# Masked cross-attention followed by a routed and shared expert feed-forward layer

A Trainium2 kernel in raw Bass, and a series of changes to it. Each change is traced through the code, then its result is given.

The kernel normalises `x`, runs 16-head masked attention against `ctx_t`, adds the residual, and then runs shared and top-4 routed expert layers. The engine programs that run the pipeline loop over `NB + LAST_LAG` turns of 12 units through `attention(turn_of)`; `turn.batch(lag)` picks the batch that each stage handles, so several batches are in flight at once. One PSUM tensor of eight banks is shared by hand: banks 0 to 2 for the row maxima and later the up projection, banks 3 and 4 for scores and later the spread gates, bank 5 for the attention product and later the down projection, and banks 6 and 7 for transposes and small products. The feed-forward chunks `(n, k)` start inside the last turns through `early_chunk` and finish after the loop. Ordering between engines comes from explicit semaphores, with `then_inc` on the producer and `wait_ge` on the consumer, and `bank_free` works out the wait before a shared bank is written again.

## The inputs

The reference program's inputs, by name, type and shape:

~~~text
x: float32 [8, 256, 128]
ctx_1024: float32 [8, 256, 128]
L0_xattn_Wq: float32 [128, 128]
L0_xattn_Wk: float32 [128, 128]
L0_xattn_Wv: float32 [128, 128]
L0_xattn_Wo: float32 [128, 128]
L0_xattn_bq: float32 [128]
L0_xattn_bk: float32 [128]
L0_xattn_bv: float32 [128]
L0_xattn_bo: float32 [128]
L0_ffn_shared_up: float32 [2, 64, 128]
L0_ffn_shared_down: float32 [2, 128, 64]
L0_ffn_routed_up: float32 [16, 64, 128]
L0_ffn_routed_down: float32 [16, 128, 64]
L0_ffn_router_w: float32 [16, 128]
~~~

## The kernel

This version passes the check below. Parts that the changes do not touch are left out, as marked.

~~~python
from contextlib import ExitStack
import numpy as np
import concourse.bass as bass
from concourse import mybir
F32 = mybir.dt.float32
F32R = mybir.dt.float32r
BF16 = mybir.dt.bfloat16
U32 = mybir.dt.uint32
ALU = mybir.AluOpType
ACT = mybir.ActivationFunctionType
AX = mybir.AxisListType.X
P = 128
BANK = 512
class Turn:
    def __init__(self, at, first, batches):
        self.at, self.first, self.batches = at, first, batches
    def batch(self, lag):
        c = self.at - lag
        return None if isinstance(c, int) and not 0 <= c < self.batches else c
    def side(self, lag):
        return (self.first - lag) % 2
def count(n):
    return max(n, 0) if isinstance(n, int) else n
def xattn_moe_kernel(nc, x, ctx_t, wq_t, wk_t, wv_t, wo_t, bq, bk, bv, bo, sup_t, rup_t, sdown, rdown, router_t,
                     ident, ident_bf, future, spread, expert_no, head_rows, out):
    NB, S, E = x.shape
    T = NB * S
    H, DH = 16, 8
    QB = S // P
    G, J = 4, 4
    UNITS = 12
    NR, TOPK = router_t.shape[1], 4
    NCH = (sup_t.shape[1] + rup_t.shape[1]) // P
    NTT = T // P
    NCT = T // BANK
    PAIRS = ((0, 3), (0, 4), (0, 5), (1, 3), (1, 4), (2, 3))
    MROWS, MROW0 = 2, 96
    VW = 32
    VSTEP = VW // DH
    LAST_LAG = 4
    X_PARTS = ((0, 2), (2, 4), (4, 8), (8, 12), (12, 16))
    QK_TICK = 1
    x_v = x.rearrange("b (t p) e -> p (b t) e", p=P)
    out_v = out.rearrange("b (t p) e -> p (b t) e", p=P)
    with ExitStack() as stack:
        def sb(name, shape, dt):
            return stack.enter_context(nc.sbuf_tensor("sb_" + name, shape, dt))
        def sem(name):
            return stack.enter_context(nc.semaphore("s_" + name))
        psum = stack.enter_context(nc.psum_tensor("psum", [P, 8, BANK], F32))
        BANK_M, MB, BANK_S, SB, BANK_PV, BANK_A, BANK_B = 0, 3, 3, 2, 5, 6, 7
# ... lines 52 to 74 left out
        ones_b = sb("ones_b", [MROWS * H, S], BF16)
        x2 = sb("x2", [P, NTT, E], F32)
        xn = sb("xn", [P, NTT, E], F32)
        xn_t = sb("xn_t", [E, T], F32)
        st1 = sb("st1", [P, NTT, 6], F32)
        mv1 = sb("mv1", [P, NTT, 2], F32)
        var1 = sb("var1", [P, NTT], F32)
        rs1 = sb("rs1", [P, NTT], F32)
        halfs = sb("halfs", [P, NTT], F32)
        ctx3 = [sb(f"ctx{s}", [E, S], F32) for s in range(3)]
        qk2 = [sb(f"qk{s}", [P, 6, S], BF16) for s in range(2)]
        qk_res = sb("qk_res", [P, 2, S], F32)
        qk_op = [sb(f"qk_op{s}", [P, H, 2, S], BF16) for s in range(2)]
        q_op, k_op = [o[:, :, 0, :] for o in qk_op], [o[:, :, 1, :] for o in qk_op]
        v_op = [sb(f"v_op{s}", [P, QB, H, VW], F32) for s in range(2)]
        mx = [sb(f"mx{s}", [P, QB, H], F32) for s in range(2)]
        m_parts = [sb(f"m_parts{h}", [P, QB, P // 8, H // 2], BF16) for h in range(2)]
        m_t = [sb(f"m_t{h}", [MROWS * H // 2, S], BF16) for h in range(2)]
        probs = [sb(f"probs{g}", [P, J * S + J * P], F32) for g in range(G)]
# ... lines 94 to 121 left out
        UP_BANKS, NF = 3, 4
        DOWN_LAG = 3
# ... lines 124 to 153 left out
        stats2, rstd2, xn2_done = sem("stats2"), sem("rstd2"), sem("xn2_done")
        xn2t_ps, xn2t_read, xh_done, xl_done = sem("xn2t_ps"), sem("xn2t_read"), sem("xh_done"), sem("xl_done")
        r_ps, r_exp, r_step = sem("r_ps"), sem("r_exp"), sem("r_step")
        g_step, g_last = sem("g_step"), sem("g_last")
        gt_ps, gt_read = sem("gt_ps"), sem("gt_read")
        u_ps, gate_ps, u_gelu, hid_done = sem("u_ps"), sem("gate_ps"), sem("u_gelu"), sem("hid_done")
        hid_hi, hid_lo, d_ps, d_read, y_ps, y_done = (sem("hid_hi"), sem("hid_lo"), sem("d_ps"), sem("d_read"),
                                                      sem("y_ps"), sem("y_done"))
        out_done, unused = sem("out_done"), sem("unused")
        RSTEPS = 11
        block = stack.enter_context(nc.Block())
        def attention(turn_of):
            for i in range(NB + LAST_LAG):
                turn_of(Turn(i, i, NB))
        early_units = ((8, 9, 10), (0, 1, 2, 3, 4, 6, 8, 9, 10), tuple(range(UNITS)))
        early = {at: m for m, at in enumerate([(NB + 1 + i, t) for i, units in enumerate(early_units) for t in units])}
        def early_chunk(turn, t):
            m = early.get((turn.at, t)) if isinstance(turn.at, int) else None
            return None if m is None else divmod(m, NCH)
        def late(turn, t):
            return t + 2 if turn.at >= NB + 2 else t
        def last_scores(turn):
            return isinstance(turn.at, int) and turn.at == NB + 1
        def exp_units(turn, t):
            return [n for n in (2 * t, 2 * t + 1) if n < UNITS] if last_scores(turn) else [t]
        def sums(turn, t):
            c2, c3 = turn.batch(2), turn.batch(3)
            if last_scores(turn):
                steps = {1: [(c3, 3)], 3: [(c2, 0)], 4: [(c2, 1)], 6: [(c2, 2)], 7: [(c2, 3)]}
            elif isinstance(turn.at, int) and turn.at > NB + 1:
                steps = {}
            else:
                steps = {1: [(c3, 3)], 5: [(c2, 0)], 8: [(c2, 1)], 11: [(c2, 2)]}
            return [(c, g) for c, g in steps.get(t, []) if c is not None]
        def sums_read(turn, t):
            c2, c3 = turn.batch(2), turn.batch(3)
            if last_scores(turn):
                steps = {1: [(c3, 1)], 5: [(c2, 0)], 8: [(c2, 1)]}
            elif isinstance(turn.at, int) and turn.at > NB + 1:
                steps = {}
            else:
                steps = {1: [(c3, 1)], 9: [(c2, 0)]}
            return [(c, n) for c, n in steps.get(t, []) if c is not None]
        def pairs(queue, side, half, *which):
            heads = slice(half * H // 2, (half + 1) * H // 2)
            rows = slice(half * P // 2, (half + 1) * P // 2)
            for n in which:
                a, b = PAIRS[n]
                row = n // 2 + 64 * (n % 2)
                queue.dma_start(qk_op[side][row:row + 32:4, heads, :, :], qk2[side][rows, a:b + 1:b - a, :])\
                    .then_inc(op_in[half], 16)
        def weight_piece(turn, t, unit):
            at = UNITS * (turn.at - 3) + t - 3
            if not 0 <= at < 2 * UNITS or at % 3 != unit:
                return None
            w = NCH * P // 4
            return at // UNITS, slice(w * (at % UNITS // 3), w * (at % UNITS // 3) + w)
        def projection(turn, t, unit):
            if isinstance(turn.at, int) and turn.at < 2:
                return {(0, unit): Turn(0, 0, NB), (0, UNITS - 1): Turn(1, 1, NB)}.get((turn.at, t))
            return turn if t == unit and turn.batch(0) is not None else None
# ... lines 215 to 221 left out
        def bank_free(turn, bank, step):
            order = users[bank]
            at = [u[0] for u in order].index(step)
            for back in range(1, 3 * len(order)):
                name, lag, reader, per, which = order[(at - back) % len(order)]
                c = Turn(turn.at - (0 if back <= at else 1 + (back - at - 1) // len(order)), 0, NB).batch(lag)
                if c is not None:
                    return reader, count(per * c + which)
            return None
        @block.sync
        def _(sp):
            def load_x(q):
                tiles = slice(*X_PARTS[q])
                sp.dma_start(x2[:, tiles, :], x_v[:, tiles, :]).then_inc(x_in[q], 16)
            def load_ctx(c):
                sp.wait_ge(v_ps, count(c - 2))
                sp.dma_start(ctx3[c % 3][:, :], ctx_t[:, c * S:(c + 1) * S]).then_inc(ctx_in[c % 2], 16)
            load_x(0)
            sp.dma_start(id_f[:, :], ident).then_inc(id_in, 16)
            def operands(c, side, half):
                if c < 2:
                    sp.wait_ge(zeros_set[side], 2)
                if c == 1:
                    sp.wait_ge(m_ps, 1)
                sp.wait_ge(s_ps, count(UNITS * (c - 2) + UNITS // 2 * (half + 1)))
                sp.wait_ge(qk_hi, 2 * c + 2)
                pairs(sp, side, half, 0)
# ... lines 249 to 252 left out
            def maxima(c, side, half):
                heads = slice(half * H // 2, (half + 1) * H // 2)
                sp.wait_ge(mt_read, count(2 * c + 1 + half))
                sp.dma_start(q_op[side][MROW0:MROW0 + MROWS, heads, :], m_t[half][:, :]).then_inc(m_in[half], 16)
            def turn_of(turn):
# ... lines 258 to 294 left out
                    operands(c, turn.side(0), 0)
                c = turn.batch(1)
                if c is not None:
                    maxima(c, turn.side(1), 0)
                if turn.at == 2:
                    for dst, src in ((up_f[:, 0:P], sup_t), (up_f[:, P:NCH * P], rup_t), (dn_f[:, 0:E], sdown),
                                     (dn_f[:, E:NCH * E].rearrange("p (c h) -> p c h", h=E), rdown), (spr_b[:, :, :], spread)):
                        sp.dma_start(dst, src).then_inc(ff_in, 16)
            attention(turn_of)
            with sp.Fori(0, NCT) as n:
                sp.wait_ge(y_done, n + 2)
                sp.dma_start(out_v[:, bass.ds(n * (BANK // P), BANK // P), :], y).then_inc(out_done, 16)
            sp.wait_ge(out_done, 16 * (NCT + 1))
        @block.gpsimd
        def _(pool):
            nc.gpsimd.memset(zero[:, :], 0.0).then_inc(zero_set, 1)
            nc.gpsimd.memset(halfs[:, :], -0.5).then_inc(half_set, 1)
            def rstd_1(q):
                tiles = slice(*X_PARTS[q])
                pool.wait_ge(stats1, 2 * tiles.stop)
                nc.gpsimd.tensor_scalar(var1[:, tiles], mv1[:, tiles, 1], 1e-5, None, ALU.add).then_inc(rstd1, 1)
                pool.wait_ge(rstd1, 2 * q + 1)
                nc.gpsimd.tensor_tensor(rs1[:, tiles], var1[:, tiles], halfs[:, tiles], ALU.pow).then_inc(rstd1, 1)
            def lo_part(dst, full, high, n=slice(None)):
                return nc.gpsimd.tensor_tensor(dst[:, n], full[:, n], high[:, n].bitcast(F32), ALU.subtract)
            def select(c, t):
                g, u = divmod(t, 3)
                pool.wait_ge(s_exp, count(UNITS * c + t + 1))
                if u < 2:
                    v = probs[g][:, u * BANK:(u + 1) * BANK].rearrange("p (j q) -> p j q", j=2)[:, :, 0:P]
                else:
                    v = probs[g][:, J * S:J * S + J * P].rearrange("p (j q) -> p j q", j=J)
                nc.gpsimd.affine_select(out=v, in_=v, compare_op=ALU.is_ge, fill=0.0, base=0,
                                        pattern=[[0, v.shape[1]], [1, P]], channel_multiplier=-1).then_inc(s_mask, 1)
            def add_bo(q):
                tiles = slice(4 * q, 4 * q + 4)
                pool.wait_ge(xn_done, 4 * q + 4)
                pool.wait_ge(bo_done, 1)
                nc.gpsimd.tensor_tensor(x2[:, tiles, :], x2[:, tiles, :],
                                        bo_sb[:, :].unsqueeze(1).to_broadcast([P, 4, E]), ALU.add).then_inc(resid, 1)
            def project(turn):
                c = turn.batch(0)
                qk = qk2[turn.side(0)]
                pool.wait_ge(qk_mid, count(c + 1))
                nc.gpsimd.tensor_tensor(qk[:, 2:6:3, :], qk_res[:, :, :], qk[:, 1:5:3, :], ALU.subtract).then_inc(qk_lo, 1)
            def split_gates(c):
                pool.wait_ge(r_step, RSTEPS * (c + 1))
                nc.gpsimd.tensor_copy(g_parts[:, :, 0, :], gate[:, :, :]).then_inc(g_step, 1)
                pool.wait_ge(g_step, c + 1)
                nc.gpsimd.tensor_tensor(g_parts[:, :, 1, :], gate[:, :, :], g_parts[:, :, 0, :].bitcast(F32), ALU.subtract)\
                    .then_inc(g_last, 1)
            def turn_of(turn):
                for t in range(UNITS):
                    c = turn.batch(4)
                    if t == 0 and c is not None:
                        pool.wait_ge(stats2, count(4 * c + 4))
                        nc.gpsimd.tensor_scalar(var2[:, :], mv2[:, :, 1], 1e-5, None, ALU.add).then_inc(rstd2, 1)
                        pool.wait_ge(rstd2, count(2 * c + 1))
                        nc.gpsimd.tensor_tensor(rs2[:, :], var2[:, :], halfs[:, 0:QB], ALU.pow).then_inc(rstd2, 1)
# ... lines 354 to 405 left out
        def _(act):
# ... lines 407 to 414 left out
            def gelu(n, k):
                at = n * NCH + k
                act.wait_ge(u_ps, at + 1)
                act.wait_ge(hid_done, count(at - NF + 1))
                nc.scalar.activation(gel[buf[k]], psum[:, k % UP_BANKS, :], ACT.Gelu).then_inc(u_gelu, 1)
            def high(n, k):
                at = n * NCH + k
                act.wait_ge(hid_done, at + 1)
                act.wait_ge(d_ps, count(at - NF + 1))
                nc.scalar.copy(hid_h[buf[k]][:, :], hid[buf[k]]).then_inc(hid_hi, 1)
            def read_d(n):
                act.wait_ge(d_ps, (n + 1) * NCH)
                act.wait_ge(y_ps, n + 1)
                nc.scalar.copy(y_t, psum[:, 5, :]).then_inc(d_read, 1)
            def chunk(n, k, first):
                gelu(n, k)
                if k > 0:
                    high(n, k - 1)
                elif not first:
                    high(n - 1, NCH - 1)
                if k == DOWN_LAG - 1 and not first:
                    read_d(n - 1)
            def read_gates(c):
                act.wait_ge(gt_ps, c + 1)
                nc.scalar.copy(gate_t[:, c * S:(c + 1) * S], psum[:, BANK_A, 0:S]).then_inc(gt_read, 1)
            def read_xn(q):
                act.wait_ge(xnt_ps, q + 1)
                a, b = X_PARTS[q]
                nc.scalar.copy(xn_t[:, P * a:P * b], psum[:, xn_bank[q], 0:P * (b - a)]).then_inc(xnt_read, 1)
            def read_pv(c, n):
                act.wait_ge(pv_ps, count(G * c + 2 * n + 2))
                act.wait_ge(num_in, count(16 * c))
                act.wait_ge(den_in, count(16 * c))
                nc.scalar.copy(o_raw[:, 2 * n:2 * n + 2, :].rearrange("p g q -> p (g q)"), psum[:, BANK_PV, :])\
                    .then_inc(pv_read, 1)
            def read_maxima(c, half):
                act.wait_ge(mt_ps, count(2 * c + 1 + half))
                act.wait_ge(m_in[half], count(16 * c))
                nc.scalar.copy(m_t[half][:, :], psum[0:MROWS * H // 2, BANK_B, 0:S // 2].bitcast(BF16)).then_inc(mt_read, 1)
# ... lines 454 to 463 left out
            def turn_of(turn):
                for t in range(UNITS):
                    c = turn.batch(2)
                    for n in exp_units(turn, t) if c is not None else []:
                        g, u = divmod(n, 3)
                        act.wait_ge(s_ps, count(UNITS * c + n + 1))
                        nc.scalar.activation(probs[g][:, u * BANK:(u + 1) * BANK], psum[:, BANK_S + n % SB, :], ACT.Exp,
                                             scale=float(DH) ** -0.5).then_inc(s_exp, 1)
# ... lines 472 to 474 left out
                    if piece is not None:
                        which, cols = piece
                        act.wait_ge(ff_in, 16 * 5)
                        nc.scalar.copy((up_h, dn_h)[which][:, cols], (up_f, dn_f)[which][:, cols]).then_inc(w_hi, 1)
                    if turn.at == 5 and t in (2, 4, 7, 9):
                        if t == 2:
                            act.wait_ge(pads_set, 3)
                        cols = slice(2 * (2, 4, 7, 9).index(t), 2 * (2, 4, 7, 9).index(t) + 2)
                        nc.scalar.copy(spr[0:2 * NR, P * cols.start:P * cols.stop],
                                       spr_b[0:2 * NR, cols, :].rearrange("p c e -> p (c e)")).then_inc(spr_set, 1)
                    for c, n in sums_read(turn, t):
                        read_pv(c, n)
# ... lines 487 to 490 left out
                    if t == late(turn, 3) and c is not None:
                        act.wait_ge(xn2t_ps, count(c + 1))
                        nc.scalar.copy(xn2_t[:, :], psum[:, BANK_B, 0:S]).then_inc(xn2t_read, 1)
                        nc.scalar.copy(xh[:, bass.ds(c * S, S)], psum[:, BANK_B, 0:S]).then_inc(xh_done, 1)
                    c = turn.batch(1)
                    if t == 7 and c is not None:
# ... lines 497 to 503 left out
                        act.wait_ge(v_ps, count(c + 1))
                        act.wait_ge(pv_ps, count(G * (c - 1)))
                        if isinstance(c, int) and c < 2:
                            act.wait_ge(v_ones_set, 2)
                        nc.scalar.copy(v_op[turn.side(1)][:, :, :, 0:VW:VSTEP],
                                       psum[:, BANK_A, 0:QB * P].rearrange("p (a h d) -> p a h d", a=QB, h=H)).then_inc(v_read, 1)
                    c = turn.batch(4)
                    if t == 11 and c is not None and turn.at < NB + 2:
                        read_gates(c)
                    if (turn.at, t) == (NB + 3, 2):
                        read_gates(NB - 2)
                    if isinstance(turn.at, int) and (turn.at, t) in xn_units:
                        read_xn(xn_units[turn.at, t])
                    if (turn.at, t) == (0, 9):
                        act.wait_ge(zeros_set[0], 2)
                        act.wait_ge(qk_hi, 2)
                        pairs(act, 0, 1, 0)
                    at = early_chunk(turn, t)
                    if at == (1, 0):
# ... lines 523 to 529 left out
                    act.wait_ge(qk_lo, 1)
                    pairs(act, 0, 1, 2, 5)
            read_xn(0)
            attention(turn_of)
            for m in range(len(early), NCT * NCH):
                chunk(*divmod(m, NCH), False)
                if divmod(m, NCH) == (NCT - 2, NCH - 2):
                    read_gates(NB - 1)
            high(NCT - 1, NCH - 1)
            read_d(NCT - 1)
        @block.vector
        def _(dve):
            def gated(n, k):
                at = n * NCH + k
                dve.wait_ge(u_gelu, at + 1)
                dve.wait_ge(hid_lo, count(at - NF + 1))
                if k == 0:
                    nc.vector.tensor_copy(hid[buf[k]], gel[buf[k]]).then_inc(hid_done, 1)
                else:
                    dve.wait_ge(gate_ps, (NCH - 1) * n + k)
                    nc.vector.tensor_tensor(hid[buf[k]], gel[buf[k]], psum[:, 3 + k % 2, :], ALU.mult)\
                        .then_inc(hid_done, 1)
            def low(n, k):
                at = n * NCH + k
                dve.wait_ge(hid_hi, at + 1)
                dve.wait_ge(d_ps, count(at - NF + 1))
                nc.vector.tensor_tensor(hid_l[buf[k]][:, :], hid[buf[k]], hid_h[buf[k]][:, :].bitcast(F32),
                                        ALU.subtract).then_inc(hid_lo, 1)
            def finish(n):
                dve.wait_ge(y_ps, n + 2)
                dve.wait_ge(out_done, 16 * (n + 1))
                nc.vector.tensor_tensor(y, psum[:, BANK_B, :].rearrange("p (a e) -> p a e", e=E),
                                        x2[:, bass.ds(n * (BANK // P), BANK // P), :], ALU.add).then_inc(y_done, 1)
            def chunk(n, k, first):
                gated(n, k)
                if k > 0:
                    low(n, k - 1)
                elif not first:
                    low(n - 1, NCH - 1)
                if (n, k) == (2, 0):
                    finish(0)
                if k == DOWN_LAG + 1 and n > 1:
                    finish(n - 1)
            def stats_1(q):
                tiles = range(*X_PARTS[q])
                dve.wait_ge(x_in[q], 16)
                for a in tiles:
                    nc.vector.bn_stats(st1[:, a, :], x2[:, a, :]).then_inc(stats1, 1)
                for n, a in enumerate(tiles):
                    dve.wait_ge(stats1, 2 * tiles[0] + n + 1)
                    nc.vector.bn_aggr(mv1[:, a, :], st1[:, a, :]).then_inc(stats1, 1)
                dve.wait_ge(stats1, 2 * tiles[-1] + 2)
            def apply_1(q):
                dve.wait_ge(rstd1, 2 * q + 2)
                for a in range(*X_PARTS[q]):
                    nc.vector.tensor_scalar(xn[:, a, :], x2[:, a, :], mv1[:, a, 0:1], rs1[:, a:a + 1],
                                            ALU.subtract, ALU.mult).then_inc(xn_done, 1)
            def split_maxima(c, side, half):
# ... lines 588 to 590 left out
                if c == 0:
                    dve.wait_ge(pads_set, 2)
                dve.wait_ge(m_max, count(UNITS * c + UNITS // 2 * (half + 1)))
                dve.wait_ge(mt_ps, count(2 * c - 1 + half))
                nc.vector.tensor_scalar(high, m, -1.0, None, ALU.mult).then_inc(m_split, 1)
# ... lines 596 to 598 left out
                def after(n):
                    dve.wait_ge(r_step, count(RSTEPS * c + n))
# ... lines 601 to 637 left out
            def turn_of(turn):
                for t in range(UNITS):
# ... lines 640 to 661 left out
                    if (turn.at, t) == (1, 8):
                        dve.wait_ge(c_in, 16 * 7)
                        nc.vector.tensor_copy(bv_all[:, :], bv_sb[:, :].to_broadcast([P, P])).then_inc(bv_spread, 1)
                    p = projection(turn, t, QK_TICK + 1)
                    if p is not None:
# ... lines 667 to 675 left out
                    if t == 9 and c is not None:
                        dve.wait_ge(rden_ps, count(c + 1))
                        dve.wait_ge(num_in, count(16 * (c + 1)))
                        dve.wait_ge(o_ps, count(c))
                        nc.vector.tensor_tensor(att[:, :], psum[:, BANK_B, 0:S], num[:, :], ALU.mult).then_inc(att_done, 1)
                    c = turn.batch(3)
                    if t == 11 and c is not None:
# ... lines 683 to 685 left out
                        nc.vector.tensor_tensor(rows, psum[:, BANK_B, 0:QB * P].rearrange("p (a e) -> p a e", a=QB), rows,
                                                ALU.add).then_inc(x2_done, 1)
                        dve.wait_ge(x2_done, count(c + 1))
                        dve.wait_ge(rstd2, count(2 * c))
# ... lines 690 to 704 left out
                if turn.at == 1:
                    dve.wait_ge(bv_ps, 1)
                    nc.vector.tensor_tensor(bo_sb[:, :], bo_sb[:, :], psum[:, BANK_S, 0:E], ALU.add).then_inc(bo_done, 1)
            for side in range(2):
                nc.vector.memset(v_op[side][:, :, :, :], 1.0).then_inc(v_ones_set, 1)
            for q in range(2):
                stats_1(q)
                apply_1(q)
            attention(turn_of)
            for m in range(len(early), NCT * NCH):
                chunk(*divmod(m, NCH), False)
            low(NCT - 1, NCH - 1)
            finish(NCT - 1)
        @block.tensor
        def _(pe):
            mm = nc.tensor.matmul
            def wait_bank(turn, bank, step):
                got = bank_free(turn, bank, step)
                if got is not None:
                    pe.wait_ge(*got)
            def up(n, k):
                at = n * NCH + k
                cols = bass.ds(n * BANK, BANK)
                w = slice(P * k, P * k + P)
                pe.wait_ge(u_gelu, count(at - UP_BANKS + 1))
                mm(psum[:, k % UP_BANKS, :], up_h[:, w], xh[:, cols], start=True, stop=False)
                mm(psum[:, k % UP_BANKS, :], up_h[:, w], xl[:, cols], start=False, stop=False)
                mm(psum[:, k % UP_BANKS, :], up_l[:, w], xh[:, cols], start=False, stop=True).then_inc(u_ps, 1)
                if k > 0:
                    pe.wait_ge(hid_done, count(at - 1) if isinstance(at, int) else at - 1)
                    mm(psum[:, 3 + k % 2, :], spr[:, P * (k - 1):P * k], gate_t[:, cols], start=True, stop=True).then_inc(gate_ps, 1)
            def down(n, k):
                at = n * NCH + k
                w = slice(E * k, E * k + E)
                if k == 0:
                    pe.wait_ge(d_read, n)
                pe.wait_ge(hid_hi, at + 1)
                mm(psum[:, 5, :], dn_h[:, w], hid_h[buf[k]][:, :], start=(k == 0), stop=False)
                mm(psum[:, 5, :], dn_l[:, w], hid_h[buf[k]][:, :], start=False, stop=False)
                pe.wait_ge(hid_lo, at + 1)
                mm(psum[:, 5, :], dn_h[:, w], hid_l[buf[k]][:, :], start=False, stop=(k == NCH - 1)).then_inc(d_ps, 1)
            def transpose_y(n):
                pe.wait_ge(d_read, n + 1)
                pe.wait_ge(y_done, n + 1)
                for a in range(BANK // P):
                    last = nc.tensor.transpose(psum[:, BANK_B, P * a:P * a + P], y_t[:, P * a:P * a + P], id_f[:, :])
                last.then_inc(y_ps, 1)
            def chunk(n, k, first):
                up(n, k)
                if k >= DOWN_LAG:
                    down(n, k - DOWN_LAG)
                elif not first:
                    down(n - 1, NCH - DOWN_LAG + k)
                if n > 0 and k == (NCH - 1 if n == 1 else DOWN_LAG):
                    transpose_y(n - 1)
            def transpose_xn(q):
                a, b = X_PARTS[q]
                pe.wait_ge(xn_done, b)
                if q == 2:
                    pe.wait_ge(xnt_read, q - 1)
                if q > 2:
                    pe.wait_ge(mt_read, 2 * (q - 2))
                for n in range(b - a):
                    last = nc.tensor.transpose(psum[:, xn_bank[q], P * n:P * n + P], xn[:, a + n, :], id_f[:, :])
                last.then_inc(xnt_ps, 1)
            def max_unit(c, side, t):
                g, u = divmod(t, 3)
                if t % 6 == 0:
                    pe.wait_ge(op_in[t // 6], count(96 * (c + 1)))
                pe.wait_ge(m_max, count(UNITS * c + t - MB + 1))
                bank = psum[:, BANK_M + t % MB, :]
                if u < 2:
# ... lines 777 to 783 left out
                else:
# ... lines 785 to 787 left out
                    for n in range(J):
                        last = mm(v[:, n, :], q_op[side][0:MROW0, J * g + n, 0:P], k_op[side][0:MROW0, J * g + n, 0:P],
                                  start=False, stop=(n == J - 1), skip_group_check=True)
                last.then_inc(m_ps, 1)
            def exp_unit(c, side, t):
                g, u = divmod(t, 3)
                if t % 6 == 0:
                    pe.wait_ge(m_in[t // 6], count(16 * (c + 1)))
                pe.wait_ge(s_exp, count(UNITS * c + t - SB + 1))
                if (c, t) == (0, 0):
                    pe.wait_ge(bo_done, 1)
                bank = psum[:, BANK_S + t % SB, :]
                if u < 2:
                    for n in range(2):
                        h = J * g + 2 * u + n
                        last = mm(bank[:, S * n:S * n + S], k_op[side][:, h, 0:P], q_op[side][:, h, :], start=True, stop=True)
                else:
                    for n in range(J):
                        h = J * g + n
                        last = mm(bank[:, P * n:P * n + P], k_op[side][:, h, P:2 * P], q_op[side][:, h, P:2 * P],
                                  start=True, stop=True)
                last.then_inc(s_ps, 1)
            def pv(c, side, g):
                pe.wait_ge(s_mask, count(UNITS * c + 3 * g + 3))
                if g == 0:
                    pe.wait_ge(v_read, count(c + 1))
                if g % 2 == 0:
                    pe.wait_ge(pv_read, count(2 * c + g // 2))
                col = S * (g % 2)
                bank = psum[:, BANK_PV, :]
                for j in range(J):
                    mm(bank[32 * j:32 * j + 32, col:col + S], v_op[side][:, 0, J * g + j, :],
                       probs[g][:, S * j:S * j + S], start=True, stop=False)
                for j in range(J):
                    last = mm(bank[32 * j:32 * j + 32, col + P:col + S], v_op[side][:, 1, J * g + j, :],
                              probs[g][:, J * S + P * j:J * S + P * j + P], start=False, stop=True)
                last.then_inc(pv_ps, 1)
            def transpose_maxima(turn, c, half):
                pe.wait_ge(m_split, count(4 * c + 2 * half + 2))
                if half == 0 and turn.at in (2, 3):
                    pe.wait_ge(xnt_read, turn.at + 2)
                wait_bank(turn, BANK_B, f"max{half}")
                bank = psum[:, BANK_B, :].bitcast(BF16)
                for a in range(QB):
                    last = nc.tensor.transpose(bank[:, P * a:P * a + P],
                                               m_parts[half][:, a, :, :].rearrange("p m h -> p (m h)"), id_b[:, :])
                last.then_inc(mt_ps, 1)
            def transpose_gates(turn, c):
                pe.wait_ge(g_last, c + 1)
                wait_bank(turn, BANK_A, "gates")
                for a in range(QB):
                    last = nc.tensor.transpose(psum[:, BANK_A, P * a:P * a + P],
                                               g_parts[:, a, :, :].rearrange("p n r -> p (n r)").bitcast(F32), id_f[:, :])
                last.then_inc(gt_ps, 1)
            def project(turn):
                c = turn.batch(0)
                pe.wait_ge(ctx_in[c % 2], 16 * (c // 2 + 1))
                wait_bank(turn, BANK_A, "qk")
                mm(psum[:, BANK_A, S:2 * S], wk_sb[:, :], ctx3[c % 3][:, :], start=True, stop=True)
                if isinstance(c, int):
                    pe.wait_ge(xnt_read, c + 1 if c < 2 else c // 2 + 2)
                mm(psum[:, BANK_A, 0:S], wq_sb[:, :], xn_t[:, bass.ds(c * S, S)], start=True, stop=True).then_inc(qk_ps, 1)
            def turn_of(turn):
                for t in range(UNITS):
                    c = turn.batch(1)
                    if c is not None:
                        max_unit(c, turn.side(1), t)
                    c = turn.batch(2)
                    if c is not None:
                        for n in exp_units(turn, t):
                            exp_unit(c, turn.side(2), n)
                        if t == 0:
                            transpose_maxima(turn, c, 1)
                    for c, g in sums(turn, t):
                        pv(c, turn.side(3 if g == 3 and not (last_scores(turn) and t > 1) else 2), g)
                    p = projection(turn, t, QK_TICK)
                    if p is not None:
                        project(p)
                    c = turn.batch(4)
                    if t == late(turn, 3) and c is not None:
                        pe.wait_ge(xn2_done, count(QB * (c + 1)))
                        wait_bank(turn, BANK_B, "xn2")
                        for a in range(QB):
                            last = nc.tensor.transpose(psum[:, BANK_B, P * a:P * a + P], xn2[:, a, :], id_f[:, :])
                        last.then_inc(xn2t_ps, 1)
                    if t == late(turn, 5) and c is not None:
                        pe.wait_ge(xn2t_read, count(c + 1))
                        wait_bank(turn, BANK_A, "router")
                        for a in range(QB):
                            last = mm(psum[:, BANK_A, NR * a:NR * a + NR], xn2_t[:, P * a:P * a + P], rw_sb[:, :],
                                      start=True, stop=True)
                        last.then_inc(r_ps, 1)
                    c = turn.batch(1)
                    if t == 7 and c is not None:
                        transpose_maxima(turn, c, 0)
                    if t == 9 and c is not None:
# ... lines 884 to 886 left out
                        for a in range(QB):
                            last = mm(psum[:, BANK_A, P * a:P * a + P], ctx3[c % 3][:, P * a:P * a + P], wv_sb[:, :],
                                      start=True, stop=True)
                        last.then_inc(v_ps, 1)
                    c = turn.batch(3)
                    if t == 9 and c is not None:
                        pe.wait_ge(rden_in, count(16 * (c + 1)))
                        wait_bank(turn, BANK_B, "rden")
                        mm(psum[:, BANK_B, 0:S], hrow[:, :], rden_h[:, :], start=True, stop=True).then_inc(rden_ps, 1)
                    if t == 11 and c is not None:
                        pe.wait_ge(att_done, count(c + 1))
                        wait_bank(turn, BANK_B, "o")
                        for a in range(QB):
                            last = mm(psum[:, BANK_B, P * a:P * a + P], att[:, P * a:P * a + P], wo_sb[:, :],
                                      start=True, stop=True)
                        last.then_inc(o_ps, 1)
                    c = turn.batch(4)
                    if t == 11 and c is not None and turn.at < NB + 2:
                        transpose_gates(turn, c)
                    if (turn.at, t) == (NB + 3, 2):
                        transpose_gates(Turn(NB + 2, NB + 2, NB), NB - 2)
                    if isinstance(turn.at, int) and (turn.at, t) in xn_units:
                        transpose_xn(xn_units[turn.at, t])
                    at = early_chunk(turn, t)
                    if at == (0, 0):
                        pe.wait_ge(w_lo, 8)
                        pe.wait_ge(spr_set, 4)
                        pe.wait_ge(ff_in, 16 * 5)
                        pe.wait_ge(xl_done, BANK // S)
                        pe.wait_ge(gt_read, BANK // S + 1)
                        pe.wait_ge(m_max, UNITS * NB)
                        pe.wait_ge(s_exp, UNITS * NB)
                    if at == (0, 1):
                        pe.wait_ge(pv_read, 2 * NB)
                    if at == (1, NCH - 1):
                        pe.wait_ge(xh_done, NB)
                    if at == (2, 0):
                        pe.wait_ge(xl_done, 3 * BANK // S)
                        pe.wait_ge(gt_read, 3 * BANK // S + 1)
                    if at == (1, 0):
                        pe.wait_ge(xl_done, 2 * BANK // S)
                        pe.wait_ge(gt_read, 2 * BANK // S + 1)
                    if at is not None:
                        chunk(*at, at[0] == 0)
                if not isinstance(turn.at, int):
                    return
                if turn.at == 0:
                    pe.wait_ge(mask_in, 32)
                if turn.at == 1:
                    pe.wait_ge(bv_spread, 1)
                    mm(psum[:, BANK_S, 0:E], bv_all[:, :], wo_sb[:, :], start=True, stop=True).then_inc(bv_ps, 1)
                    pe.wait_ge(ones_in, 32)
                    pe.wait_ge(xnt_read, 3)
            pe.sem_inc(y_ps, 1)
            pe.sem_inc(y_done, 1)
            pe.sem_inc(out_done, 16)
            pe.wait_ge(id_in, 16)
            transpose_xn(0)
            pe.wait_ge(w_in, 64)
            attention(turn_of)
            for m in range(len(early), NCT * NCH):
                if divmod(m, NCH) == (NCT - 1, 0):
                    pe.wait_ge(xl_done, NB)
                    pe.wait_ge(gt_read, NB + 1)
                chunk(*divmod(m, NCH), False)
                if divmod(m, NCH) == (NCT - 2, NCH - 2):
                    transpose_gates(Turn(NB + 3, NB + 3, NB), NB - 1)
            for k in range(NCH - DOWN_LAG, NCH):
                down(NCT - 1, k)
            transpose_y(NCT - 1)
def kernel(x, ctx_1024, L0_xattn_Wq, L0_xattn_Wk, L0_xattn_Wv, L0_xattn_Wo, L0_xattn_bq, L0_xattn_bk, L0_xattn_bv,
           L0_xattn_bo, L0_ffn_shared_up, L0_ffn_shared_down, L0_ffn_routed_up, L0_ffn_routed_down, L0_ffn_router_w):
    import concourse.bacc as bacc
    import ml_dtypes
    from concourse.bass_utils import run_bass_kernel_spmd
    nb, s, e = x.shape
    heads, dh = 16, 8
    n = np.arange(e).reshape(2, heads // 2, dh).transpose(0, 2, 1).reshape(-1)
    r = np.arange(e).reshape(4, 4, dh).transpose(1, 2, 0).reshape(-1)
    n_routed, ed, _ = L0_ffn_routed_up.shape
    n_shared = L0_ffn_shared_up.shape[0]
    pairs = n_routed // 2
    spread = np.zeros((3, n_routed, pairs, 128), np.float32)
    for c in range(pairs):
        for half in range(2):
            spread[:, 2 * c + half, c, ed * half:ed * half + ed] = 1.0
    head_rows = np.zeros((heads, 4, dh, 4), np.float32)
    for h in range(heads):
        head_rows[h, h // 4, :, h % 4] = 1.0
    future = np.where(np.arange(128)[None, :] > np.arange(128)[:, None], -1e30, 0.0)
    arrays = {
        "x": x,
        "ctx_t": np.asarray(ctx_1024).reshape(nb * s, e).T,
        "wq_t": np.asarray(L0_xattn_Wq)[n].T,
        "wk_t": np.asarray(L0_xattn_Wk)[n].T,
        "wv_t": np.asarray(L0_xattn_Wv).T,
        "wo_t": np.asarray(L0_xattn_Wo)[:, r].T,
        "bq": np.asarray(L0_xattn_bq)[n][:, None],
        "bk": np.asarray(L0_xattn_bk)[n][:, None],
        "bv": np.asarray(L0_xattn_bv)[r][:, None],
        "bo": L0_xattn_bo,
        "sup_t": np.asarray(L0_ffn_shared_up).reshape(n_shared * ed, e).T,
        "rup_t": np.asarray(L0_ffn_routed_up).reshape(n_routed * ed, e).T,
        "sdown": np.asarray(L0_ffn_shared_down).transpose(0, 2, 1).reshape(n_shared * ed, e),
        "rdown": np.asarray(L0_ffn_routed_down).transpose(0, 2, 1).reshape(pairs, 128, e).transpose(1, 0, 2),
        "router_t": np.asarray(L0_ffn_router_w).T,
        "ident": np.eye(128, dtype=np.float32),
        "ident_bf": np.eye(128).astype(ml_dtypes.bfloat16),
        "future": future.astype(ml_dtypes.bfloat16),
        "spread": spread.reshape(3 * n_routed, pairs, 128).astype(ml_dtypes.bfloat16),
        "expert_no": np.arange(n_routed, dtype=np.float32),
        "head_rows": head_rows.reshape(heads, e),
    }
    nc = bacc.Bacc("TRN2", target_bir_lowering=False, num_devices=1)
    given, args = {}, []
    for name, a in arrays.items():
        a = np.ascontiguousarray(a)
        given[f"in_{name}"] = a
        args.append(nc.dram_tensor(f"in_{name}", a.shape, mybir.dt.from_np(a.dtype), kind="ExternalInput").ap())
    args.append(nc.dram_tensor("out_0", (nb, s, e), mybir.dt.float32, kind="ExternalOutput").ap())
    xattn_moe_kernel(nc, *args)
    got = run_bass_kernel_spmd(nc, [given], core_ids=[0])
    return got.results[0]["out_0"]
~~~

## The check

Each version is built for the chip and then run in the instruction-level simulator with its race detector on. The run must end, and the outputs must be finite and agree with the reference within bounds. A version can fail by a data race (a PSUM bank conflict among them), a semaphore race, a deadlock, NaN or inf, wrong values, a read of memory that it has not written, or a refusal by the build. The simulator fills memory that was never written with NaN and refuses most reads of bytes that still belong to an earlier tile.

## Change 1, to the kernel above

This one passes the check and is taken as given; a later change starts from it.

~~~diff
--- before.py
+++ after.py
@@ -160,6 +160,7 @@
         hid_hi, hid_lo, d_ps, d_read, y_ps, y_done = (sem("hid_hi"), sem("hid_lo"), sem("d_ps"), sem("d_read"),
                                                       sem("y_ps"), sem("y_done"))
         out_done, unused = sem("out_done"), sem("unused")
+        d_half, y_half, y_sum = ([sem(f"{name}{h}") for h in range(2)] for name in ("d_half", "y_half", "y_sum"))
         RSTEPS = 11
         block = stack.enter_context(nc.Block())
         def attention(turn_of):
@@ -301,10 +302,12 @@
                                      (dn_f[:, E:NCH * E].rearrange("p (c h) -> p c h", h=E), rdown), (spr_b[:, :, :], spread)):
                         sp.dma_start(dst, src).then_inc(ff_in, 16)
             attention(turn_of)
-            with sp.Fori(0, NCT) as n:
+            for n in range(NCT - 1):
                 sp.wait_ge(y_done, n + 2)
-                sp.dma_start(out_v[:, bass.ds(n * (BANK // P), BANK // P), :], y).then_inc(out_done, 16)
-            sp.wait_ge(out_done, 16 * (NCT + 1))
+                sp.dma_start(out_v[:, n * (BANK // P):(n + 1) * (BANK // P), :], y).then_inc(out_done, 16)
+            sp.wait_ge(y_sum[0], 1)
+            sp.dma_start(out_v[:, NTT - 4:NTT - 2, :], y[:, 0:2, :]).then_inc(out_done, 16)
+            sp.wait_ge(out_done, 16 * (NCT + 2))
         @block.gpsimd
         def _(pool):
             nc.gpsimd.memset(zero[:, :], 0.0).then_inc(zero_set, 1)
@@ -510,7 +513,7 @@
                     c = turn.batch(4)
                     if t == 11 and c is not None and turn.at < NB + 2:
                         read_gates(c)
-                    if (turn.at, t) == (NB + 3, 2):
+                    if (turn.at, t) == (NB + 3, 6):
                         read_gates(NB - 2)
                     if isinstance(turn.at, int) and (turn.at, t) in xn_units:
                         read_xn(xn_units[turn.at, t])
@@ -536,7 +539,12 @@
                 if divmod(m, NCH) == (NCT - 2, NCH - 2):
                     read_gates(NB - 1)
             high(NCT - 1, NCH - 1)
-            read_d(NCT - 1)
+            act.wait_ge(d_ps, NCT * NCH)
+            act.wait_ge(y_ps, NCT)
+            for h in range(2):
+                nc.scalar.copy(y_t[:, S * h:S * h + S], psum[:, 5, S * h:S * h + S]).then_inc(d_half[h], 1)
+            act.wait_ge(y_sum[1], 1)
+            act.dma_start(out_v[:, NTT - 2:NTT, :], y[:, 2:4, :]).then_inc(out_done, 16)
         @block.vector
         def _(dve):
             def gated(n, k):
@@ -714,7 +722,12 @@
             for m in range(len(early), NCT * NCH):
                 chunk(*divmod(m, NCH), False)
             low(NCT - 1, NCH - 1)
-            finish(NCT - 1)
+            dve.wait_ge(out_done, 16 * NCT)
+            for h in range(2):
+                dve.wait_ge(y_half[h], 1)
+                nc.vector.tensor_tensor(y[:, 2 * h:2 * h + 2, :],
+                                        psum[:, BANK_B - h, 0:S].rearrange("p (a e) -> p a e", e=E),
+                                        x2[:, NTT - 4 + 2 * h:NTT - 2 + 2 * h, :], ALU.add).then_inc(y_sum[h], 1)
         @block.tensor
         def _(pe):
             mm = nc.tensor.matmul
@@ -909,12 +922,8 @@
                         transpose_xn(xn_units[turn.at, t])
                     at = early_chunk(turn, t)
                     if at == (0, 0):
-                        pe.wait_ge(w_lo, 8)
                         pe.wait_ge(spr_set, 4)
-                        pe.wait_ge(ff_in, 16 * 5)
-                        pe.wait_ge(xl_done, BANK // S)
                         pe.wait_ge(gt_read, BANK // S + 1)
-                        pe.wait_ge(m_max, UNITS * NB)
                         pe.wait_ge(s_exp, UNITS * NB)
                     if at == (0, 1):
                         pe.wait_ge(pv_read, 2 * NB)
@@ -953,7 +962,12 @@
                     transpose_gates(Turn(NB + 3, NB + 3, NB), NB - 1)
             for k in range(NCH - DOWN_LAG, NCH):
                 down(NCT - 1, k)
-            transpose_y(NCT - 1)
+            pe.wait_ge(y_done, NCT)
+            for h in range(2):
+                pe.wait_ge(d_half[h], 1)
+                for a in (2 * h, 2 * h + 1):
+                    last = nc.tensor.transpose(psum[:, BANK_B - h, P * (a % 2):P * (a % 2) + P], y_t[:, P * a:P * a + P], id_f[:, :])
+                last.then_inc(y_half[h], 1)
 def kernel(x, ctx_1024, L0_xattn_Wq, L0_xattn_Wk, L0_xattn_Wv, L0_xattn_Wo, L0_xattn_bq, L0_xattn_bk, L0_xattn_bv,
            L0_xattn_bo, L0_ffn_shared_up, L0_ffn_shared_down, L0_ffn_routed_up, L0_ffn_routed_down, L0_ffn_router_w):
     import concourse.bacc as bacc
~~~

## Change 2, to the kernel above

~~~diff
--- before.py
+++ after.py
@@ -811,6 +811,8 @@
                 pe.wait_ge(s_mask, count(UNITS * c + 3 * g + 3))
                 if g == 0:
                     pe.wait_ge(v_read, count(c + 1))
+                if (c, g) == (0, 0):
+                    pe.wait_ge(bo_done, 1)
                 if g % 2 == 0:
                     pe.wait_ge(pv_read, count(2 * c + g // 2))
                 col = S * (g % 2)
@@ -934,9 +936,9 @@
                     pe.wait_ge(mask_in, 32)
                 if turn.at == 1:
                     pe.wait_ge(bv_spread, 1)
-                    mm(psum[:, BANK_S, 0:E], bv_all[:, :], wo_sb[:, :], start=True, stop=True).then_inc(bv_ps, 1)
+                    pe.wait_ge(xnt_read, 3)
+                    mm(psum[:, BANK_PV, 0:E], bv_all[:, :], wo_sb[:, :], start=True, stop=True).then_inc(bv_ps, 1)
                     pe.wait_ge(ones_in, 32)
-                    pe.wait_ge(xnt_read, 3)
             pe.sem_inc(y_ps, 1)
             pe.sem_inc(y_done, 1)
             pe.sem_inc(out_done, 16)
~~~

The change moves the output of the `bv_all` matmul from `BANK_S` to `BANK_PV`, puts its `xnt_read` wait first, and makes the first `pv` wait for `bo_done`. Two things are to be checked: whether earlier contents of `BANK_PV` have been read before that matmul writes there, and whether the addition into `bo_sb` reads the bank that the matmul wrote.

At the end of turn 1 the PE can have issued `transpose_xn` only for q = 0, 1 and 2. For q = 3 it waits for `mt_read` 2, and the second maxima transpose of batch 0 belongs to `batch(2)`, unit 0 of turn 2. `pe.wait_ge(xnt_read, 3)` now stands before the matmul, so those three results have been copied out, whichever banks `xn_bank` names. The first `pv` also belongs to turn 2. Bank 5 holds nothing unread when the matmul writes it.

The DVE waits for `bv_ps` 1 and then adds `psum[:, BANK_S, 0:E]`, which is bank 3, columns 0 to 127. The diff leaves that line alone, while `bv_ps` now announces a product in bank 5.

With the old matmul gone, the printed lines that write bank 3 by name are those of `exp_unit` and, from turn `NB + 1` on, the spread gates in `up`. The first `exp_unit` call, `(c, t) == (0, 0)`, waits for `bo_done` 1, which this same addition raises. So the addition reads bank 3 before any score reaches it, and unless `xn_bank`, which is not printed, names bank 3, nothing has written it. On a chip, by the Trainium skill's PSUM page, it would add whatever the previous kernel left there.

Verdict: it reads memory that it has not written, or goes out of bounds.

Result: the version read memory that it had not written, or went out of bounds.

~~~text
RuntimeError: Attempt to read data for psum tensor psum (id: 1) accessed memory that's uninitialized
~~~

## Change 3, on top of change 1

~~~diff
--- before.py
+++ after.py
@@ -739,10 +739,17 @@
                 at = n * NCH + k
                 cols = bass.ds(n * BANK, BANK)
                 w = slice(P * k, P * k + P)
+                if at == 0:
+                    pe.wait_ge(w_lo, 8)
+                    pe.wait_ge(xl_done, BANK // S)
+                    pe.wait_ge(m_max, UNITS * NB)
                 pe.wait_ge(u_gelu, count(at - UP_BANKS + 1))
                 mm(psum[:, k % UP_BANKS, :], up_h[:, w], xh[:, cols], start=True, stop=False)
                 mm(psum[:, k % UP_BANKS, :], up_h[:, w], xl[:, cols], start=False, stop=False)
                 mm(psum[:, k % UP_BANKS, :], up_l[:, w], xh[:, cols], start=False, stop=True).then_inc(u_ps, 1)
+            def spread_gates(n, k):
+                at = n * NCH + k
+                cols = bass.ds(n * BANK, BANK)
                 if k > 0:
                     pe.wait_ge(hid_done, count(at - 1) if isinstance(at, int) else at - 1)
                     mm(psum[:, 3 + k % 2, :], spr[:, P * (k - 1):P * k], gate_t[:, cols], start=True, stop=True).then_inc(gate_ps, 1)
@@ -763,7 +770,9 @@
                     last = nc.tensor.transpose(psum[:, BANK_B, P * a:P * a + P], y_t[:, P * a:P * a + P], id_f[:, :])
                 last.then_inc(y_ps, 1)
             def chunk(n, k, first):
-                up(n, k)
+                if n > 0 or k > 1:
+                    up(n, k)
+                spread_gates(n, k)
                 if k >= DOWN_LAG:
                     down(n, k - DOWN_LAG)
                 elif not first:
@@ -871,6 +880,8 @@
                             exp_unit(c, turn.side(2), n)
                         if t == 0:
                             transpose_maxima(turn, c, 1)
+                    if (turn.at, t) in ((NB + 1, 2), (NB + 1, 5)):
+                        up(0, t // 3)
                     for c, g in sums(turn, t):
                         pv(c, turn.side(3 if g == 3 and not (last_scores(turn) and t > 1) else 2), g)
                     p = projection(turn, t, QK_TICK)
~~~

The change splits `spread_gates` out of `up`, issues `up(0, 0)` and `up(0, 1)` at units 2 and 5 of turn `NB + 1`, and adds three waits where `at == 0`. Two things are to be checked: whether those `w_lo`, `xl_done` and `m_max` counts are reached without later PE work, and whether each `spread_gates` call still finds its bank and `gate_t` ready.

With 16 tiles and S = 256, `NB` is 8. At unit 0 of turn 9, `transpose_maxima(turn, c, 1)` for batch 7 waits for `m_split` 32, and `split_maxima` first waits for `m_max` 84 + 12 = 96. That count stands before unit 2. `weight_piece` gives its last piece at unit 2 of turn 5. `xl_done` 2 concerns batches 0 and 1, whose `xn2` the PE transposed at unit 3 of turns 4 and 5, the last lag being 4.

At unit 11 of turn 8 the PE waited for `att_done` 6, raised by the DVE in turn 8. The DVE had waited in turn 7 for `rstd2` 8, raised by Pool at unit 0 of turn 7. `s_exp` 83 puts ACT in turn 8. No count needs later PE work.

`spread_gates(0, 0)` issues nothing. `spread_gates(0, 1)` runs at unit 9, after unit 8 waited for `spr_set` 4, `gt_read` 3 and `s_exp` 96, so `gate_t` and banks 3 and 4 are ready. Later calls wait for `hid_done` `at - 1`, which covers every chunk up to `at - 2`, and so every earlier gate read of their bank.

Verdict: it passes the check.

Result: the version passed the check.

## Change 4, on top of change 3

~~~diff
--- before.py
+++ after.py
@@ -927,7 +927,7 @@
                     c = turn.batch(4)
                     if t == 11 and c is not None and turn.at < NB + 2:
                         transpose_gates(turn, c)
-                    if (turn.at, t) == (NB + 3, 2):
+                    if (turn.at, t) == (NB + 3, 6):
                         transpose_gates(Turn(NB + 2, NB + 2, NB), NB - 2)
                     if isinstance(turn.at, int) and (turn.at, t) in xn_units:
                         transpose_xn(xn_units[turn.at, t])
~~~

The change moves the PE's `transpose_gates` for batch `NB - 2` from unit 2 to unit 6 of turn `NB + 3`. Two things are to be checked: whether `BANK_A` is free at unit 6 and is read by `read_gates` before the router matmuls write it, and whether every `gt_ps` and `gt_read` wait around that unit is met by work issued ahead of it.

In turn 11 only `batch(4)` exists, so `BANK_A` serves the router and gate steps alone. The router matmuls of batch 6 ran at unit 7 of turn 10. `transpose_gates` waits for `g_last` 7, and `split_gates(6)` waits for `r_step` 77, all 11 steps of seven batches, so those logits have been consumed. ACT's `read_gates(NB - 2)` already stands at unit 6. The router matmuls of batch 7 follow at unit 7 behind `wait_bank(turn, BANK_A, "router")`; the other steps that come earlier in turn 11 have no batch in range, so `bank_free` steps back to turn 10, whose gates belong to batch 6. The same order protects `g_parts`: `split_gates(7)` waits for `r_step` 88, whose last 11 steps need the logits of those router matmuls, so it overwrites `g_parts` after the transposes have read it.

Batches 0 to 5 give six `gt_ps` increments at unit 11 of turns 4 to 9, and the moved transpose gives the seventh, which `read_gates(6)` awaits. On the PE it precedes the wait at `(2, 0)` in the same unit. That wait asks for `gt_read` 7, one above six batches, just as `NB + 1` stands for eight, so batch 6 is not in it.

Earlier PE waits reach ACT only through unit 5: `u_gelu` 15 is unit 2, `xh_done` 8 is unit 5. No circle forms.

Verdict: it passes the check.

Result: the version passed the check.
